# A change to a kernel

A Trainium2 kernel in raw Bass. Each change is traced through the code before it is run; then its result is given, and at the end why.

## The inputs

From the reference program:

~~~python
kernel_name = 'mk_gnn_preln_d1_gnn_r64_4ef14d'
~~~

The reference program's inputs, by name, type and shape:

~~~text
x: float32 [100000, 64]
src: int32 [50000]
dst: int32 [50000]
edge_attr_32: float32 [50000, 32]
L0_gnn_W1: float32 [64, 64]
L0_gnn_b1: float32 [64]
L0_gnn_We1: float32 [32, 64]
L0_gnn_att1: float32 [64]
L0_gnn_bias1: float32 [64]
L0_gnn_W2: float32 [64, 64]
L0_gnn_b2: float32 [64]
L0_gnn_We2: float32 [32, 64]
L0_gnn_att2: float32 [64]
L0_gnn_bias2: float32 [64]
~~~

## The kernel

This version passes the check below. Parts that the changes do not touch are left out, as marked.

~~~python
from contextlib import ExitStack
import concourse.bass as bass
# ... lines 3 to 8 stand in the diff
P = 128
T = 8
D = 64
DE = 32
W = D + DE
NEG_SLOPE = 0.2
EPS = 1e-5
# ... lines 16 to 18 left out
LN_STEPS = 19
SM_STEPS = 7
AG_STEPS = 11
AT_STEPS = 4
def gnn_kernel(nc, x, src, dst, ea, W1, b1, We1, att1, bias1, W2, b2, We2, att2, bias2, out):
# ... lines 24 to 26 left out
    U = C // T
# ... lines 28 to 33 left out
    F = T * D
# ... lines 35 to 43 left out
    with ExitStack() as ctx:
        def sb(name, shape, dt=F32):
            return ctx.enter_context(nc.sbuf_tensor(name, shape, dt))
# ... lines 47 to 67 left out
        iota_p = sb("iota_p", [P, 1])
# ... lines 69 to 77 left out
        w2d = sb("w2d", [P, P])
        w12 = sb("w12", [P, P])
# ... lines 80 to 82 left out
        vecs = sb("vecs", [P, 4])
        vsum = sb("vsum", [P, 1])
        vrep = sb("vrep", [P, P])
        zb = sb("zb", [P, 2])
# ... lines 87 to 94 stand in the diff
        LA = sb("LA", [P, 2, T, DE])
        ST = sb("ST", [P, 2, W, T])
        H1 = sb("H1", [P, 2, T, D])
        ZE = sb("ZE", [P, 2, F])
        TD = sb("TD", [P, 2, 2, F])
        OD = sb("OD", [P, 2, 2 * T, D])
        EL = sb("EL", [P, 2, F])
# ... lines 102 to 108 stand in the diff
        nmr = sb("nmr", [P, 2, 4 * T])
        htd = sb("htd", [P, 2, F])
        hts = sb("hts", [P, 2, F])
        mz = sb("mz", [P, 4, F])
        V = sb("V", [P, W, T])
        RM = sb("RM", [P, W, T])
        h1t = sb("h1t", [P, F])
        tmpf = sb("tmpf", [P, 2, T, D])
        fin = sb("fin", [P, 4, T])
        pT = [ps(f"pT{i}", [P, F]) for i in range(2)]
        pM = ps("pM", [P, F])
        pS = ps("pS", [P, F])
        pY = ps("pY", [P, 2, F])
        pZ = ps("pZ", [P, F])
# ... lines 123 to 129 left out
        xh = sb("xh", [P, D])
        hh = sb("hh", [P, D])
# ... lines 132 to 141 left out
        fixv = sb("fixv", [P, 2, D])
        fixt = sb("fixt", [D, P])
        zfix = sb("zfix", [P, D])
        tailc = sb("tailc", [P, D])
# ... lines 146 to 152 stand in the diff
        names = {}
        class Sems:
# ... lines 155 to 169 left out
        def known(k, n):
            return not isinstance(k, int) or k >= n
# ... lines 172 to 177 left out
        def wait(eng, signal, value, went_on):
            eng.wait_ge(signal, value)
            if not isinstance(value, int):
                eng.sem_inc(went_on, 1)
        block = ctx.enter_context(nc.Block())
        @block.sync
        def _(sp):
            wait(sp, s["pads_set"], 1, s["sp_went_on"])
# ... lines 186 to 200 left out
            for g in range(2):
                q = slice(g * D, (g + 1) * D)
                sp.dma_start(w1d[q, q], W1).then_inc(s["weights_in"], 16)
                sp.dma_start(w2d[q, q], W2).then_inc(s["weights_in"], 16)
                for l, (we_l, att_l) in enumerate(((We1, att1), (We2, att2))):
                    sp.dma_start(attp[q, l, g:g + 1], att_l.rearrange("(p c) -> p c", c=1)).then_inc(s["weights_in"], 16)
# ... lines 207 to 213 stand in the diff
            def load_unit(k, r):
# ... lines 215 to 221 stand in the diff
                                 ).then_inc(s[f"dense_in{r}"], 16)
                    sp.dma_start(X[0:TAILP, r, 3 * T:4 * T, :], x[n0 + DB:N, :].rearrange("(p t) d -> p t d", p=TAILP)
                                 ).then_inc(s[f"dense_in{r}"], 16)
                else:
                    for b in range(2):
                        sp.dma_start(X[:, r, (2 + b) * T:(3 + b) * T, :],
                                     x[bass.ds(n0 + b * DB, DB), :].rearrange("(p t) d -> p t d", p=P)
                                     ).then_inc(s[f"dense_in{r}"], 16)
                if not known(k, 2):
                    wait(sp, s["ea_padded"], 32, s["sp_went_on"])
                else:
                    wait(sp, s["ea_turned"], k - 1, s["sp_went_on"])
                    wait(sp, s["attr_step"], (k - 1) * AT_STEPS, s["sp_went_on"])
                sp.dma_start(EA[:, r, :, :].rearrange("p t f -> p (t f)"),
                             ea_cols[:, bass.ds(k * (T * DE), T * DE)]).then_inc(s[f"ea_in{r}"], 16)
            def turn(k, r):
                if not isinstance(k, int) or k + 1 < U:
                    load_unit(k + 1, 1 - r)
                if not isinstance(k, int) or k < U:
                    wait(sp, s[f"gathered{r}"], gathered(k, r), s["sp_went_on"])
                    sp.dma_start(xd_all[bass.ds(k * P, P), :],
                                 X[:, r, T:2 * T, :].rearrange("p t d -> p (t d)")).then_inc(s[f"xd_saved{r}"], 16)
                    wait(sp, s["el_ready"], k + 1, s["sp_went_on"])
                    sp.dma_start(el_all[bass.ds(k * P, P), :], EL[:, r, :]).then_inc(s[f"el_saved{r}"], 16)
                    wait(sp, s["z_dense_ready"], k + 1, s["sp_went_on"])
# ... lines 247 to 313 left out
            for r in range(2):
                wait(sp, s[f"out_dense_saved{r}"], 32 * ((U + 1 - r) // 2), s["sp_went_on"])
                wait(sp, s[f"state2_saved{r}"], 16 * ((U + 1 - r) // 2), s["sp_went_on"])
            wait(sp, s["out_fixed"], 16, s["sp_went_on"])
        @block.gpsimd
        def _(pool):
            pool.memset(ident[:, :], 0.0).then_inc(s["ident_zero"], 1)
            wait(pool, s["ident_zero"], 1, s["pool_went_on"])
# ... lines 322 to 332 left out
                                        in_offset=None, bounds_check=limit, oob_is_err=False).then_inc(signal, 16)
# ... lines 334 to 340 stand in the diff
                wait(pool, s["gidx_ready"], k + 1, s["pool_went_on"])
                for t in range(2 * T):
                    gather(X[:, r, t, :], x, gidx[:, r, t:t + 1], s[f"gathered{r}"])
            wait(pool, s["gat_i_ready"], 2, s["pool_went_on"])
            turns(pool, 0, 3, U, turn)
            for r in range(2):
                wait(pool, s[f"state_saved{r}"], 16 * ((U + 1 - r) // 2), s["pool_went_on"])
            wait(pool, s["head_idx"], 1, s["pool_went_on"])
            gather(HB[:, :], st_all, smi[:, 0:1], s["head_in"])
            gather(xh[:, :], x, smi[:, 1:2], s["head_in"])
            for r in range(2):
                wait(pool, s[f"z_dense_saved{r}"], 32 * ((U + 1 - r) // 2), s["pool_went_on"])
                wait(pool, s[f"z_edge_saved{r}"], 16 * ((U + 1 - r) // 2), s["pool_went_on"])
            wait(pool, s["zfix_ready"], 1, s["pool_went_on"])
            scatter(z_all, smi[:, 3:4], zfix[:, :], s["z_patched"], U * P * T - 1)
            scatter(z_tab, smi[:, 2:3], zfix[:, :], s["z_fixed"], N - 1)
            wait(pool, s["z_fixed"], 16, s["pool_went_on"])
            gather(tailc[:, :], z_tab, smi[:, 4:5], s["tail_in"])
            gather(zh[:, :], z_tab, smi[:, 1:2], s["zh_in"])
            def turn2(k, r):
                u = (U - 1) - k
                if known(k, 2):
                    wait(pool, s[f"z_scattered{r}"], scattered(k - 2, r), s["pool_went_on"])
# ... lines 364 to 404 left out
        def link(eng, name, ins, also=None, n=1):
            links[name] = links.get(name, 0) + 1
            ins.then_inc(s[name], 1)
            eng.wait_ge(s[name], links[name])
            if also is not None:
                eng.sem_inc(also, n)
        links = {}
        def bc(ap, n):
            return ap.unsqueeze(2).to_broadcast([P, ap.shape[1], n])
        def weave(*chains):
            chains = list(chains)
            while chains:
                for c in list(chains):
                    if next(c, "end") == "end":
                        chains.remove(c)
        def softmax_logits(dve, k, q, n):
# ... lines 421 to 426 left out
            base = n * SM_STEPS
# ... lines 428 to 430 left out
            dve.wait_ge(step, base + 1)
            dve.tensor_tensor(dx[0], m_all[:, a], far[:, a], ALU.add).then_inc(step, 1)
            dve.tensor_tensor(dx[1], L, m, ALU.subtract).then_inc(step, 1)
            dve.tensor_tensor(mx8[:, :], m, Ls, ALU.max).then_inc(step, 1)
            yield
            dve.wait_ge(step, base + 4)
            dve.tensor_tensor(dx[0], dx[0], m, ALU.subtract).then_inc(step, 1)
# ... lines 438 to 444 stand in the diff
            base = n * AG_STEPS
# ... lines 446 to 452 stand in the diff
            dve.wait_ge(step, base + 2)
            dve.scalar_tensor_tensor(out=V[:, 0:D, 0], in0=prev, scalar=EX[:, q, 0:1], in1=V[:, 0:D, 0],
                                     op0=ALU.mult, op1=ALU.add).then_inc(step, 1)
            dve.tensor_tensor(fin[:, 0, :], den_all[:, b], ex[2], ALU.mult).then_inc(step, 1)
            yield
            dve.wait_ge(step, base + 4)
            dve.wait_ge(s["decay_ready"], n + 1)
            before_state()
            dve.tensor_tensor_scan(acc.rearrange("p f t -> p (f t)"), RM[:, 0:D, :].rearrange("p f t -> p (f t)"),
                                   V[:, 0:D, :].rearrange("p f t -> p (f t)"), 0.0, ALU.mult, ALU.add
                                   ).then_inc(step, 1)
            dve.tensor_tensor(fin[:, 0, :], fin[:, 0, :], ex[3], ALU.add).then_inc(step, 1)
            yield
            dve.wait_ge(step, base + 6)
            dve.reciprocal(fin[:, 1, :], fin[:, 0, :]).then_inc(step, 1)
            yield
            dve.wait_ge(step, base + 7)
            dve.tensor_tensor(fin[:, 2, :], ex[2], fin[:, 1, :], ALU.mult).then_inc(step, 1)
            dve.tensor_tensor(fin[:, 3, :], ex[3], fin[:, 1, :], ALU.mult).then_inc(step, 1)
            yield
# ... lines 473 to 479 stand in the diff
        def _(dve):
# ... lines 481 to 504 left out
            link(dve, "setup", dve.tensor_copy(dext[:, 1:C + 1], dst_i[:, :]))
            link(dve, "setup", dve.tensor_copy(dext[:, 0:1], edge_i[:, 0:1]))
            link(dve, "setup", dve.tensor_copy(dext[:, C + 1:C + 2], edge_i[:, 1:2]))
            link(dve, "setup", dve.tensor_copy(gat_i[:, :, 0, :], src_i[:, :].rearrange("p (u t) -> p u t", t=T)))
            link(dve, "setup", dve.tensor_scalar(gat_i[:, :, 1, :], dext[:, 1:C + 1].rearrange("p (u t) -> p u t", t=T),
                              float(N - 1), None, ALU.min), s["gat_i_ready"], 2)
            link(dve, "setup", dve.tensor_tensor(same[:, 0:C], dext[:, 1:C + 1], dext[:, 0:C], ALU.is_equal))
            link(dve, "setup", dve.tensor_tensor(notlast[:, :], dext[:, 1:C + 1], dext[:, 2:C + 2], ALU.is_equal))
            link(dve, "setup", dve.tensor_scalar(eq0[:, :], dext[:, 1:C + 1], dext[:, 1:2], None, ALU.is_equal))
            link(dve, "setup", dve.tensor_copy(sm[:, 0:1], same[:, 0:1]))
            link(dve, "setup", dve.tensor_copy(sm[:, 1:2], eq0[:, C - 1:C]))
            link(dve, "setup", dve.tensor_scalar(lastm[:, :], notlast[:, :], -1.0, 1.0, ALU.mult, ALU.add))
            link(dve, "setup", dve.memset(same[:, 0:1], 0.0))
            link(dve, "setup", dve.tensor_scalar(far[:, :], same[:, 0:C], 1.0, -FAR, ALU.subtract, ALU.mult))
            link(dve, "setup", dve.tensor_scalar(tmpc[:, :], same[:, 1:C + 1], -1.0, 1.0, ALU.mult, ALU.add))
            link(dve, "setup", dve.tensor_scalar(tmpd[:, :], eq0[:, :], sm[:, 0:1], None, ALU.mult))
            link(dve, "setup", dve.tensor_tensor_scan(cnt[:, :], same[:, 0:C], ones[:, 0:1].to_broadcast([P, C]), 0.0,
                                                      ALU.mult, ALU.add))
            link(dve, "setup", dve.reciprocal(rcnt[:, :], cnt[:, :]))
            link(dve, "setup", dve.tensor_scalar(tmpd[:, :], tmpd[:, :], -1.0, 1.0, ALU.mult, ALU.add))
            link(dve, "setup", dve.tensor_tensor(hend[:, :], eq0[:, :], tmpc[:, :], ALU.mult))
            link(dve, "setup", dve.tensor_tensor(tmpd[:, :], tmpd[:, :], lastm[:, :], ALU.mult))
            link(dve, "setup", dve.scalar_tensor_tensor(out=tmpd[:, :], in0=dext[:, 1:C + 1], scalar=SKIP,
                                                        in1=tmpd[:, :], op0=ALU.subtract, op1=ALU.mult))
            link(dve, "setup", dve.tensor_scalar(sca_i[:, :], tmpd[:, :], SKIP, None, ALU.add))
            dve.wait_ge(s["iotas"], 2)
            link(dve, "setup", dve.tensor_tensor(tmpc[:, :], hend[:, :], iota_c[:, :], ALU.mult))
            link(dve, "setup", dve.tensor_reduce(sm[:, 2:3], tmpc[:, :], AX_X, ALU.add))
            link(dve, "setup", dve.tensor_tensor(tmpc[:, :], hend[:, :], lastm[:, :], ALU.mult))
            link(dve, "setup", dve.tensor_reduce(sm[:, 3:4], tmpc[:, :], AX_X, ALU.add))
            link(dve, "setup", dve.tensor_copy(smi[:, 5:6], sm[:, 2:3]))
            link(dve, "setup", dve.tensor_scalar(smi[:, 0:1], smi[:, 5:6], 3, None, ALU.logical_shift_right))
            link(dve, "setup", dve.tensor_copy(sm[:, 4:5], smi[:, 0:1]))
            link(dve, "setup", dve.scalar_tensor_tensor(out=sm[:, 5:6], in0=sm[:, 4:5], scalar=-float(T),
                                                        in1=sm[:, 2:3], op0=ALU.mult, op1=ALU.add))
            link(dve, "setup", dve.tensor_scalar(mask8[:, :], iota_c[:, 0:T], sm[:, 5:6], None, ALU.is_equal))
            link(dve, "setup", dve.scalar_tensor_tensor(out=sm[:, 6:7], in0=sm[:, 4:5], scalar=float(P),
                                                        in1=iota_p[:, :], op0=ALU.mult, op1=ALU.add))
            link(dve, "setup", dve.tensor_copy(smi[:, 0:1], sm[:, 6:7]))
            link(dve, "setup", dve.scalar_tensor_tensor(out=sm[:, 7:8], in0=sm[:, 6:7], scalar=float(T), in1=sm[:, 5:6],
                                     op0=ALU.mult, op1=ALU.add))
            link(dve, "setup", dve.tensor_tensor(sm[:, 8:9], sm[:, 3:4], sm[:, 0:1], ALU.mult))
            link(dve, "setup", dve.scalar_tensor_tensor(out=sm[:, 9:10], in0=dext[:, 1:2], scalar=SKIP,
                                                        in1=sm[:, 8:9], op0=ALU.subtract, op1=ALU.mult))
            link(dve, "setup", dve.tensor_scalar(smi[:, 2:3], sm[:, 9:10], SKIP, None, ALU.add))
            link(dve, "setup", dve.scalar_tensor_tensor(out=sm[:, 9:10], in0=sm[:, 7:8], scalar=SKIP,
                                                        in1=sm[:, 8:9], op0=ALU.subtract, op1=ALU.mult))
            link(dve, "setup", dve.tensor_scalar(smi[:, 3:4], sm[:, 9:10], SKIP, None, ALU.add))
            link(dve, "setup", dve.tensor_scalar(smi[:, 1:2], dext[:, 1:2], float(N - 1), None, ALU.min))
            link(dve, "setup", dve.tensor_scalar(smi[:, 4:5], dext[:, C:C + 1], float(N - 1), None, ALU.min))
            link(dve, "setup", dve.tensor_tensor(sm[:, 10:11], sm[:, 0:1], sm[:, 1:2], ALU.mult))
            link(dve, "setup", dve.tensor_scalar(sm[:, 11:12], sm[:, 10:11], 1.0, -FAR, ALU.subtract, ALU.mult))
            link(dve, "setup", dve.tensor_scalar(sm[:, 12:13], sm[:, 0:1], 1.0, -FAR, ALU.subtract, ALU.mult), s["head_idx"], 1)
# ... lines 558 to 564 left out
            link(dve, "setup", dve.tensor_scalar(zb[:, 0:1], vecs[:, 0:1], 2.0, None, ALU.mult))
            link(dve, "setup", dve.tensor_tensor(cb[:, :], rows[:, 0, :], rows[:, 1, :], ALU.add))
            link(dve, "setup", dve.tensor_tensor(vsum[:, :], vecs[:, 0:1], vecs[:, 1:2], ALU.add))
            link(dve, "setup", dve.tensor_scalar(vrep[:, :], ones[:, :], vsum[:, 0:1], None, ALU.mult), s["weights_made"], 1)
            dve.wait_ge(s["w1_turned"], 1)
# ... lines 570 to 577 stand in the diff
                base = k * AT_STEPS
                Va = V[:, D:W, :]
                dve.wait_ge(s[f"ea_in{r}"], dma_uses(k, r))
                dve.tensor_copy(Va.rearrange("p f t -> p t f"), EA[:, r, :, :]).then_inc(step, 1)
                yield
                dve.wait_ge(step, base + 1)
                dve.scalar_tensor_tensor(out=V[:, D:W, 0], in0=ST[:, 1 - r, D:W, T - 1],
                                         scalar=same[:, bass.ds(k * T, 1)], in1=V[:, D:W, 0],
                                         op0=ALU.mult, op1=ALU.add).then_inc(step, 1)
                yield
                dve.wait_ge(step, base + 2)
                dve.wait_ge(s["mask_spread"], k + 1)
                if known(k, 2):
                    dve.wait_ge(s[f"state_saved{r}"], dma_uses(k - 2, r))
                dve.tensor_tensor_scan(ST[:, r, D:W, :].rearrange("p f t -> p (f t)"),
                                       RM[:, D:W, :].rearrange("p f t -> p (f t)"),
                                       Va.rearrange("p f t -> p (f t)"), 0.0, ALU.mult, ALU.add).then_inc(step, 1)
                yield
                dve.wait_ge(step, base + 3)
                if known(k, 2):
                    dve.wait_ge(s["ea_turned"], k - 1)
# ... lines 599 to 635 stand in the diff
                yield
                dve.wait_ge(step, base + 3)
                dve.scalar_tensor_tensor(out=t[3], in0=t[1], scalar=0.25, in1=t[1],
                                         op0=ALU.mult, op1=ALU.mult).then_inc(step, 1)
                dve.tensor_scalar(t[4], t[2], 1.0 / D, EPS, ALU.mult, ALU.add).then_inc(step, 1)
                dve.tensor_scalar(mean, t[0], 0.5, None, ALU.mult).then_inc(step, 1)
                yield
                dve.wait_ge(step, base + 6)
                dve.tensor_tensor(t[5], t[3], t[4], ALU.add).then_inc(step, 1)
                yield
                dve.wait_ge(step, base + 7)
                dve.tensor_scalar(t[6].bitcast(I32), t[5].bitcast(I32), 1, None,
                                  ALU.logical_shift_right).then_inc(step, 1)
                yield
                dve.wait_ge(step, base + 8)
                dve.tensor_scalar(rs.bitcast(I32), t[6].bitcast(I32), -1.0, RSQRT_MAGIC,
                                  ALU.mult, ALU.add).then_inc(step, 1)
                yield
                n = 9
                for _ in range(3):
                    dve.wait_ge(step, base + n)
                    dve.scalar_tensor_tensor(out=t[0], in0=rs, scalar=-0.5, in1=rs,
                                             op0=ALU.mult, op1=ALU.mult).then_inc(step, 1)
                    yield
                    dve.wait_ge(step, base + n + 1)
                    dve.tensor_tensor(t[1], t[0], t[5], ALU.mult).then_inc(step, 1)
                    yield
                    dve.wait_ge(step, base + n + 2)
                    dve.scalar_tensor_tensor(out=rs, in0=t[1], scalar=1.5, in1=rs,
                                             op0=ALU.add, op1=ALU.mult).then_inc(step, 1)
# ... lines 666 to 672 stand in the diff
            def edge_rows(k, r):
                if known(k, 2):
                    dve.wait_ge(s["hd_turned"], k - 1)
                for side in range(2):
# ... lines 677 to 691 stand in the diff
                    dve.wait_ge(s[f"out_dense_saved{r}"], dma_uses(k - 2, r, 32))
# ... lines 693 to 728 stand in the diff
                    weave(mean1(k - 1, 1 - r))
# ... lines 730 to 750 left out
            def seam(layer, rT):
# ... lines 752 to 780 left out
                if layer == 0:
                    for a, b in ((D, W), (W + 1, W + 2)):
                        link(dve, "seam", dve.scalar_tensor_tensor(out=HS[:, a:b], in0=CS[:, a:b], scalar=sm[:, 0:1],
# ... lines 784 to 812 stand in the diff
                    dve.wait_ge(s["zh_in"], 16)
# ... lines 814 to 817 left out
                link(dve, "seam", dve.tensor_tensor(sm[:, 17:18], sm[:, 16:17], sm[:, 15:16], ALU.subtract))
# ... lines 819 to 825 left out
                link(dve, "seam", dve.tensor_scalar(fixv[:, 0, :], HS[:, 0:D], sm[:, 19:20], None, ALU.mult))
                link(dve, "seam", dve.scalar_tensor_tensor(out=fixv[:, 1, :], in0=node[:, :], scalar=sm[:, 20:21],
                                                           in1=fixv[:, 0, :], op0=ALU.mult, op1=ALU.add))
# ... lines 829 to 835 stand in the diff
                u = (U - 1) - k
                a = bass.ds(u * T, T)
                base = k * (T + 1)
# ... lines 839 to 843 left out
                for n, t in enumerate(reversed(range(T))):
                    prev = ZB[:, r, t + 1, :] if t + 1 < T else (ZB[:, 1 - r, 0, :] if known(k, 1) else tailc[:, :])
                    wait(dve, s["back_step"], base + n + 1, s["dve_went_on"])
# ... lines 847 to 849 left out
                wait(dve, s["back_step"], base + T + 1, s["dve_went_on"])
                dve.sem_inc(s["zd_ready"], 1)
            turns(dve, 0, 3, U, turn2)
# ... lines 853 to 876 stand in the diff
                act.wait_ge(s["soft_step"], n * SM_STEPS + SM_STEPS)
                act.activation(EX[:, q, :], DX[:, q, :], ACT.Exp).then_inc(s["exps_ready"], 1)
                act.wait_ge(s["exps_ready"], n + 1)
                if known(n, 1):
                    act.wait_ge(s["agg_step"], (n - 1) * AG_STEPS + 5)
                act.activation(RM[:, 0:D, 1:T], EX[:, q, 1:T].unsqueeze(1).to_broadcast([P, D, T - 1]),
                               ACT.Copy).then_inc(s["decay_ready"], 1)
# ... lines 884 to 891 left out
            def mask(k):
                if known(k, 1):
                    act.wait_ge(s["attr_step"], (k - 1) * AT_STEPS + 3)
                act.activation(RM[:, D:W, 1:T],
                               same[:, bass.ds(k * T + 1, T - 1)].unsqueeze(1).to_broadcast([P, DE, T - 1]),
                               ACT.Copy).then_inc(s["mask_spread"], 1)
            def dense_rows(k, r, b):
                if b == 0:
                    act.wait_ge(s["stats_step"], k * LN_STEPS + LN_STEPS)
                    if known(k, 2):
                        act.wait_ge(s["dense1_turned"], k - 1)
                for t in range(b * T, (b + 1) * T):
                    c = slice(2 * T + t, 2 * T + t + 1)
                    last = act.activation(HD[:, r, t, :], X[:, r, 2 * T + t, :], ACT.Relu,
                                          bias=nmr[:, r, c], scale=rstd[:, r, c])
                last.then_inc(s["dense0_normed" if b == 0 else "dense_normed"], 1)
            def unit(k, r):
                for b, nm in enumerate(("hs", "hd")):
# ... lines 910 to 916 stand in the diff
                if known(k, 2):
# ... lines 918 to 923 stand in the diff
                for b in range(2):
# ... lines 925 to 927 left out
                    act.activation(htd[:, b, :], pT[1 - b][:, :], ACT.Copy).then_inc(s[f"dense{b}_out"], 1)
                act.wait_ge(s["z_dense_made"], k + 1)
                if known(k, 2):
                    act.wait_ge(s[f"z_dense_saved{r}"], dma_uses(k - 2, r, 32))
# ... lines 932 to 939 stand in the diff
                    act.wait_ge(s["z_edge_made"], k)
                act.activation(h1t[:, :], pT[1][:, :], ACT.Copy).then_inc(s["h1t_ready"], 1)
# ... lines 942 to 944 left out
                act.activation(ZE[:, r, :], pZ[:, :], ACT.Copy).then_inc(s["z_edge_ready"], 1)
            act.wait_ge(s["consts_ready"], 1)
# ... lines 947 to 982 left out
        def _(pe):
            def turned(to, tile, signal):
                for j in range(F // P):
                    last = pe.transpose(to[:, j * P:(j + 1) * P], tile[:, j * P:(j + 1) * P], ident[:, :])
                last.then_inc(signal, 1)
            def flat(ap):
                return ap.rearrange("p t d -> p (t d)")
            def logits(n, q, layer):
                for i, ready in enumerate(("mz_m", "mz_s")):
# ... lines 992 to 994 left out
                    for j in range(T // 2):
                        c = q * 2 * T + i * T + 2 * j
                        for h in range(2):
                            last = pe.matmul(pL[:, c:c + 2], mz[:, 2 * i + h, j * P:(j + 1) * P], attr[:, layer, h, :],
                                             start=(h == 0), stop=(h == 1))
                last.then_inc(s["logits_ready"], 1)
# ... lines 1001 to 1016 stand in the diff
                pe.wait_ge(s["attr_step"], k * AT_STEPS + AT_STEPS)
                pe.wait_ge(s["hs_out"], k + 1)
                for i, tile in enumerate((EA, LA)):
                    tile = flat(tile[:, r, :, :])
                    for j in range(2):
                        last = pe.transpose(pT[0][:, (2 * i + j) * P:(2 * i + j + 1) * P],
                                            tile[:, j * P:(j + 1) * P], ident[:, :])
                last.then_inc(s["ea_turned"], 1)
# ... lines 1025 to 1030 left out
                for j in range(T // 2):
                    last = pe.matmul(pM[:, j * P:(j + 1) * P], we[:, 0, j % 2, :],
                                     EL[:, r, j // 2 * P:(j // 2 + 1) * P], start=False, stop=True,
                                     skip_group_check=True)
                last.then_inc(s["rows_m"], 1)
# ... lines 1036 to 1038 left out
                for j in range(T // 2):
                    last = pe.matmul(pS[:, j * P:(j + 1) * P], we[:, 0, j % 2, :],
                                     EL[:, r, (2 + j // 2) * P:(3 + j // 2) * P], start=False,
                                     stop=True, skip_group_check=True)
                last.then_inc(s["rows_s"], 1)
                pe.wait_ge(s["dense0_normed"], k + 1)
                turned(pT[1], flat(HD[:, r, 0:T, :]), s["dense0_turned"])
                logits(k, r, 0)
                pe.wait_ge(s["dense_normed"], k + 1)
                turned(pT[0], flat(HD[:, r, T:2 * T, :]), s["dense1_turned"])
                if known(k, 1):
                    pe.wait_ge(s["z_dense_ready"], k)
# ... lines 1051 to 1058 stand in the diff
                if turns_ahead:
                    pe.wait_ge(s["dense0_out"], k + 2)
                turned(pT[1], flat(H1[:, r, :, :]), s["h1_turned"])
                pe.wait_ge(s["h1t_ready"], k + 1)
# ... lines 1063 to 1070 stand in the diff
                    unit(k, r)
                if known(k, 1):
                    edges(k - 1, 1 - r, not isinstance(k, int) or k < U)
# ... lines 1074 to 1076 left out
            def seam(layer):
                pe.wait_ge(s["tails_ready"], layer + 1)
                for i, c in enumerate((14, 11, 10)):
                    last = pe.transpose(pS[0:1, i * P:(i + 1) * P], sm[:, c:c + 1], ident[:, :])
                last.then_inc(s["rows_turned"], 1)
                pe.transpose(pT[0][0:W + 2, 0:P], TS[:, :], ident[:, :]).then_inc(s["tails_turned"], 1)
# ... lines 1083 to 1090 left out
                pe.transpose(pS[:, 3 * P:3 * P + 1], row[:, 1, 0:P], ident[0:1, 0:1]).then_inc(s["carries_turned"], 1)
# ... lines 1092 to 1102 left out
                for h in range(2):
                    last = pe.matmul(pL[:, 4 * T:4 * T + 1], srz[:, h, :], attr[0:D, layer, h, 0:1],
# ... lines 1105 to 1112 left out
            def turn3(k, r):
# ... lines 1114 to 1118 left out
                for j in range(T // 2):
# ... lines 1120 to 1122 left out
                    last = pe.matmul(pM[:, c], we[:, 1, j % 2, :], EL[:, r, j // 2 * P:(j // 2 + 1) * P],
# ... lines 1124 to 1126 left out
                for j in range(T // 2):
                    c = slice(j * P, (j + 1) * P)
                    pe.matmul(pS[:, c], zd[:, c], ident2[:, :], start=True, stop=False)
                    last = pe.matmul(pS[:, c], we[:, 1, j % 2, :], EL[:, r, (2 + j // 2) * P:(3 + j // 2) * P],
# ... lines 1131 to 1153 left out
~~~

## The check

Each version is built for the chip and then run in the instruction-level simulator with its race detector on. The run must end, and the outputs must be finite and agree with the reference within bounds. A version can fail by a data race, a semaphore race, a deadlock, NaN or inf, wrong values, a read of memory that it has not written, or a refusal by the build. The simulator fills memory that was never written with NaN and refuses most reads of bytes that still belong to an earlier tile.

## Change 1, to the kernel above

~~~diff
--- before.py
+++ after.py
@@ -3,6 +3,7 @@
 from concourse import mybir
 F32 = mybir.dt.float32
 I32 = mybir.dt.int32
+BF16 = mybir.dt.bfloat16
 ALU = mybir.AluOpType
 ACT = mybir.ActivationFunctionType
 AX_X = mybir.AxisListType.X
@@ -87,8 +88,12 @@
         rows = sb("rows", [P, 2, D])
         cb = sb("cb", [P, D])
         ones = sb("ones", [P, P])
+        ones_h = sb("ones_h", [P, P], BF16)
+        cb3 = sb("cb3", [P, F], BF16)
+        part = sb("part", [P, 3, D], BF16)
+        rest = sb("rest", [P, 3, D])
+        third = sb("third", [P, 3])
         X = sb("X", [P, 2, 4 * T, D])
-        XC = sb("XC", [P, 2, 2 * T, D])
         H = sb("H", [P, 2, 2 * T, D])
         HD = sb("HD", [P, 2, 2 * T, D])
         EA = sb("EA", [P, 2, T, DE])
@@ -102,7 +107,7 @@
         DX = sb("DX", [P, 2, 4 * T])
         EX = sb("EX", [P, 2, 4 * T])
         stats = sb("stats", [P, 4 * T, 6])
-        lnb = sb("lnb", [P, 2, 8, 2 * T])
+        lnb = sb("lnb", [P, 8, 4 * T])
         meanb = sb("meanb", [P, 2, 4 * T])
         mx8 = sb("mx8", [P, T])
         rstd = sb("rstd", [P, 2, 4 * T])
@@ -146,7 +151,6 @@
         ZS = sb("ZS", [P, 2, T, D])
         ZD = sb("ZD", [P, 2, T, D])
         XR = sb("XR", [P, 2, T, D])
-        XRC = sb("XRC", [P, 2, T, D])
         OE = sb("OE", [P, 2, T, D])
         ZL = sb("ZL", [P, 2, T, D])
         ZB = sb("ZB", [P, 2, T, D])
@@ -207,7 +211,7 @@
                     for v in range(2):
                         q2 = slice(v * D + g * DE, v * D + (g + 1) * DE)
                         sp.dma_start(we[q2, l, v, q], we_l).then_inc(s["weights_in"], 16)
-                for c, v in enumerate((b1, bias1, b2)):
+                for c, v in enumerate((b1, bias1, bias2)):
                     sp.dma_start(vecs[q, c:c + 1], v.rearrange("(p c) -> p c", c=1)).then_inc(s["weights_in"], 16)
             for c, v in enumerate((b2, bias2)):
                 sp.dma_start(rows[:, c, :], v.rearrange("(p c) -> p c", p=1).to_broadcast([P, D])).then_inc(s["weights_in"], 16)
@@ -215,7 +219,7 @@
                 if known(k, 2):
                     wait(sp, s["dense_stats"], k - 1, s["sp_went_on"])
                     wait(sp, s["dense_normed"], k - 1, s["sp_went_on"])
-                    wait(sp, s["xc_ready"], k - 1, s["sp_went_on"])
+                    wait(sp, s["out_dense_done"], k - 1, s["sp_went_on"])
                 n0 = k * (2 * DB)
                 if isinstance(k, int) and k == U - 1:
                     sp.dma_start(X[:, r, 2 * T:3 * T, :], x[n0:n0 + DB, :].rearrange("(p t) d -> p t d", p=P)
@@ -334,7 +338,7 @@
             def turn(k, r):
                 if known(k, 2):
                     wait(pool, s["stats_read"], k - 1, s["pool_went_on"])
-                    wait(pool, s["edges_step"], (k - 1) * 6, s["pool_went_on"])
+                    wait(pool, s["edges_step"], (k - 1) * 4, s["pool_went_on"])
                     wait(pool, s[f"xd_saved{r}"], dma_uses(k - 2, r), s["pool_went_on"])
                 pool.tensor_copy(gidx[:, r, :], gat_i[:, bass.ds(k, 1), :, :].rearrange("p u s t -> p (u s t)")
                                  ).then_inc(s["gidx_ready"], 1)
@@ -438,7 +442,7 @@
             dve.tensor_tensor(dx[2], m, mx8[:, :], ALU.subtract).then_inc(step, 1)
             dve.tensor_tensor(dx[3], Ls, mx8[:, :], ALU.subtract).then_inc(step, 1)
             yield
-        def aggregate(dve, k, q, n, hs, hd, before_state):
+        def aggregate(dve, k, q, n, hs, hd, relu, before_state):
             b = bass.ds(k * T + 1, T)
             ex = [EX[:, q, i * T:(i + 1) * T] for i in range(4)]
             step = s["agg_step"]
@@ -446,7 +450,12 @@
             acc = ST[:, q, 0:D, :]
             prev = ST[:, 1 - q, 0:D, T - 1]
             dve.wait_ge(s["exps_ready"], n + 1)
-            dve.tensor_tensor(V[:, 0:D, :].rearrange("p f t -> p t f"), hs, bc(ex[1], D), ALU.mult).then_inc(step, 1)
+            if relu:
+                dve.scalar_tensor_tensor(out=V[:, 0:D, :].rearrange("p f t -> p t f"), in0=hs, scalar=0.0,
+                                         in1=bc(ex[1], D), op0=ALU.max, op1=ALU.mult).then_inc(step, 1)
+            else:
+                dve.tensor_tensor(V[:, 0:D, :].rearrange("p f t -> p t f"), hs, bc(ex[1], D), ALU.mult
+                                  ).then_inc(step, 1)
             dve.tensor_tensor_scan(den_all[:, b], ex[0], ex[1], den_all[:, bass.ds(k * T, 1)],
                                    ALU.mult, ALU.add).then_inc(step, 1)
             yield
@@ -473,7 +482,11 @@
             dve.wait_ge(step, base + 9)
             dve.tensor_tensor(tmpf[:, 0, :, :], acc.rearrange("p f t -> p t f"), bc(fin[:, 2, :], D),
                               ALU.mult).then_inc(step, 1)
-            dve.tensor_tensor(tmpf[:, 1, :, :], hd, bc(fin[:, 3, :], D), ALU.mult).then_inc(step, 1)
+            if relu:
+                dve.scalar_tensor_tensor(out=tmpf[:, 1, :, :], in0=hd, scalar=0.0, in1=bc(fin[:, 3, :], D),
+                                         op0=ALU.max, op1=ALU.mult).then_inc(step, 1)
+            else:
+                dve.tensor_tensor(tmpf[:, 1, :, :], hd, bc(fin[:, 3, :], D), ALU.mult).then_inc(step, 1)
             yield
             dve.wait_ge(step, base + 11)
         @block.vector
@@ -570,8 +583,20 @@
             link(dve, "setup", dve.tensor_copy(w1t[:, :], pT[0][:, 0:P]), s["w1t_ready"], 1)
             dve.wait_ge(s["w12_made"], 1)
             link(dve, "setup", dve.tensor_copy(w12[:, :], pT[1][:, 0:P]))
-            link(dve, "setup", dve.tensor_scalar(zb[:, 1:2], pM[:, 0:1], vecs[:, 2:3], 2.0, ALU.add, ALU.mult))
-            link(dve, "setup", dve.tensor_tensor(cb[:, :], cb[:, :], pS[:, 0:D], ALU.add), s["consts_ready"], 1)
+            link(dve, "setup", dve.tensor_scalar(zb[:, 1:2], vecs[:, 2:3], -2.0, None, ALU.mult))
+            link(dve, "setup", dve.tensor_tensor(cb[:, :], cb[:, :], pS[:, 0:D], ALU.add))
+            for i in range(3):
+                left = cb[:, :] if i == 0 else rest[:, i - 1, :]
+                link(dve, "setup", dve.tensor_copy(part[:, i, :], left))
+                link(dve, "setup", dve.tensor_tensor(rest[:, i, :], left, part[:, i, :], ALU.subtract))
+                link(dve, "setup", dve.tensor_scalar(third[:, i:i + 1], iota_p[:, :], float(i), None, ALU.is_equal))
+                link(dve, "setup", dve.tensor_scalar(part[:, i, :], part[:, i, :], third[:, i:i + 1], None, ALU.mult))
+            link(dve, "setup", dve.tensor_tensor(part[:, 0, :], part[:, 0, :], part[:, 1, :], ALU.add))
+            link(dve, "setup", dve.tensor_tensor(part[:, 0, :], part[:, 0, :], part[:, 2, :], ALU.add))
+            link(dve, "setup", dve.tensor_copy(ones_h[:, :], ones[:, :]))
+            link(dve, "setup", dve.tensor_copy(cb3[:, :].rearrange("p (a d) -> p a d", d=D),
+                                               part[:, 0, :].unsqueeze(1).to_broadcast([P, T, D])),
+                 s["consts_ready"], 1)
             dve.wait_ge(s["consts_ready"], 1)
             def edge_attrs(k, r):
                 step = s["attr_step"]
@@ -599,37 +624,23 @@
                 dve.tensor_tensor(LA[:, r, :, :], ST[:, r, D:W, :].rearrange("p f t -> p t f"),
                                   bc(rcnt[:, bass.ds(k * T, T)], DE), ALU.mult).then_inc(step, 1)
                 yield
-            def edge_stats(k, r):
+            def row_stats(k, r):
                 dve.wait_ge(s[f"gathered{r}"], gathered(k, r))
                 for t in range(2 * T):
                     last = dve.bn_stats(stats[:, t, :], X[:, r, t, :])
                 last.then_inc(s["stats_read"], 1)
-                dve.wait_ge(s["stats_read"], k + 1)
-            def dense_stats(k, r):
                 dve.wait_ge(s[f"dense_in{r}"], dma_uses(k, r, 32))
                 for t in range(2 * T, 4 * T):
                     last = dve.bn_stats(stats[:, t, :], X[:, r, t, :])
-                    if t + 1 < 4 * T:
-                        yield
                 last.then_inc(s["dense_stats"], 1)
-                yield
-            def dense_out_terms(k, r):
-                if known(k, 2):
-                    dve.wait_ge(s["out_dense_done"], k - 1)
-                for b in range(2):
-                    c = slice(b * T, (b + 1) * T)
-                    last = dve.tensor_tensor(XC[:, r, c, :], X[:, r, (2 + b) * T:(3 + b) * T, :],
-                                             cb[:, :].unsqueeze(1).to_broadcast([P, T, D]), ALU.add)
-                    if b == 0:
-                        yield
-                last.then_inc(s["xc_ready"], 1)
-                yield
-            def norm_chain(k, r, tiles, step, buf):
+                dve.wait_ge(s["dense_stats"], k + 1)
+            def norm_chain(k, r):
                 base = k * LN_STEPS
-                me, ve, mo, vo = (stats[:, tiles, c] for c in (1, 2, 4, 5))
-                t = [lnb[:, buf, i, :] for i in range(7)]
-                rs = rstd[:, r, tiles]
-                mean = meanb[:, r, tiles]
+                step = s["stats_step"]
+                me, ve, mo, vo = (stats[:, :, c] for c in (1, 2, 4, 5))
+                t = [lnb[:, i, :] for i in range(7)]
+                rs = rstd[:, r, :]
+                mean = meanb[:, r, :]
                 dve.tensor_tensor(t[0], me, mo, ALU.add).then_inc(step, 1)
                 dve.tensor_tensor(t[1], me, mo, ALU.subtract).then_inc(step, 1)
                 dve.tensor_tensor(t[2], ve, vo, ALU.add).then_inc(step, 1)
@@ -666,7 +677,7 @@
                     yield
                     n += 3
                 dve.wait_ge(step, base + n)
-                dve.scalar_tensor_tensor(out=nmr[:, r, tiles], in0=mean, scalar=-1.0,
+                dve.scalar_tensor_tensor(out=nmr[:, r, :], in0=mean, scalar=-1.0,
                                          in1=rs, op0=ALU.mult, op1=ALU.mult).then_inc(step, 1)
                 assert n + 1 == LN_STEPS
                 yield
@@ -677,15 +688,12 @@
                     c = slice(side * T, (side + 1) * T)
                     h = H[:, r, c, :]
                     step = s["edges_step"]
-                    base = k * 6 + side * 3
+                    base = k * 4 + side * 2
                     dve.tensor_tensor(h, X[:, r, c, :], bc(meanb[:, r, c], D), ALU.subtract).then_inc(step, 1)
                     yield
                     dve.wait_ge(step, base + 1)
                     dve.tensor_tensor(h, h, bc(rstd[:, r, c], D), ALU.mult).then_inc(step, 1)
                     yield
-                    dve.wait_ge(step, base + 2)
-                    dve.tensor_scalar(h, h, 0.0, None, ALU.max).then_inc(step, 1)
-                    yield
             def out_dense(k, r):
                 dve.wait_ge(s["z_dense_ready"], k + 1)
                 if known(k, 2):
@@ -693,36 +701,32 @@
                 for b in range(2):
                     c = slice(b * T, (b + 1) * T)
                     last = dve.tensor_tensor(OD[:, r, c, :].rearrange("p t d -> p (t d)"),
-                                             XC[:, r, c, :].rearrange("p t d -> p (t d)"), TD[:, r, b, :], ALU.add)
+                                             X[:, r, (2 + b) * T:(3 + b) * T, :].rearrange("p t d -> p (t d)"),
+                                             TD[:, r, b, :], ALU.add)
                     if b == 0:
                         yield
                 last.then_inc(s["out_dense_done"], 1)
                 yield
             def mean1(k, r):
-                yield from aggregate(dve, k, r, k, H[:, r, 0:T, :], H[:, r, T:2 * T, :], lambda: None)
+                yield from aggregate(dve, k, r, k, H[:, r, 0:T, :], H[:, r, T:2 * T, :], True, lambda: None)
                 if known(k, 2):
                     dve.wait_ge(s["h1_turned"], k - 1)
                 dve.tensor_tensor(H1[:, r, :, :], tmpf[:, 0, :, :], tmpf[:, 1, :, :], ALU.add
                                   ).then_inc(s["h1_ready"], 1)
                 yield
-            def last_softmax(k, r):
-                if known(k, 1):
+            def last_unit(k, r):
+                if known(k, 1):
+                    yield from out_dense(k - 1, 1 - r)
                     yield from softmax_logits(dve, k - 1, 1 - r, k - 1)
-            def dense_ends(k, r):
-                yield from dense_out_terms(k, r)
-                if known(k, 1):
-                    yield from out_dense(k - 1, 1 - r)
             def turn(k, r):
                 if not isinstance(k, int) or k < U:
-                    edge_stats(k, r)
-                    weave(norm_chain(k, r, slice(0, 2 * T), s["edge_stats_step"], 1), dense_stats(k, r))
-                    dve.wait_ge(s["dense_stats"], k + 1)
-                    dve.wait_ge(s["edge_stats_step"], k * LN_STEPS + LN_STEPS)
-                    weave(norm_chain(k, r, slice(2 * T, 4 * T), s["stats_step"], 0), edge_rows(k, r),
-                          last_softmax(k, r))
-                    weave(edge_attrs(k, r), dense_ends(k, r))
+                    row_stats(k, r)
+                    weave(norm_chain(k, r), edge_attrs(k, r), last_unit(k, r))
+                    dve.wait_ge(s["stats_step"], k * LN_STEPS + LN_STEPS)
                     if known(k, 1):
-                        weave(mean1(k - 1, 1 - r))
+                        weave(edge_rows(k, r), mean1(k - 1, 1 - r))
+                    else:
+                        weave(edge_rows(k, r))
                 else:
                     weave(softmax_logits(dve, k - 1, 1 - r, k - 1))
                     weave(out_dense(k - 1, 1 - r))
@@ -784,29 +788,29 @@
                                                                    in1=HS[:, a:b], op0=ALU.mult, op1=ALU.add))
                     link(dve, "seam", dve.reciprocal(sm[:, 21:22], HS[:, W + 1:W + 2]))
                     link(dve, "seam", dve.tensor_scalar(loopm[:, :], HS[:, D:W], sm[:, 21:22], None, ALU.mult))
-                    mean = lnb[:, 0, 0, 0:1]
+                    mean = lnb[:, 0, 0:1]
                     link(dve, "seam", dve.bn_stats(stats[:, 0, :], xh[:, :]))
-                    link(dve, "seam", dve.tensor_tensor(lnb[:, 0, 0, 0:1], stats[:, 0, 1:2], stats[:, 0, 4:5], ALU.add))
-                    link(dve, "seam", dve.tensor_tensor(lnb[:, 0, 1, 0:1], stats[:, 0, 1:2], stats[:, 0, 4:5], ALU.subtract))
-                    link(dve, "seam", dve.tensor_tensor(lnb[:, 0, 2, 0:1], stats[:, 0, 2:3], stats[:, 0, 5:6], ALU.add))
-                    link(dve, "seam", dve.scalar_tensor_tensor(out=lnb[:, 0, 3, 0:1], in0=lnb[:, 0, 1, 0:1], scalar=0.25, in1=lnb[:, 0, 1, 0:1],
+                    link(dve, "seam", dve.tensor_tensor(lnb[:, 0, 0:1], stats[:, 0, 1:2], stats[:, 0, 4:5], ALU.add))
+                    link(dve, "seam", dve.tensor_tensor(lnb[:, 1, 0:1], stats[:, 0, 1:2], stats[:, 0, 4:5], ALU.subtract))
+                    link(dve, "seam", dve.tensor_tensor(lnb[:, 2, 0:1], stats[:, 0, 2:3], stats[:, 0, 5:6], ALU.add))
+                    link(dve, "seam", dve.scalar_tensor_tensor(out=lnb[:, 3, 0:1], in0=lnb[:, 1, 0:1], scalar=0.25, in1=lnb[:, 1, 0:1],
                                              op0=ALU.mult, op1=ALU.mult))
-                    link(dve, "seam", dve.tensor_scalar(lnb[:, 0, 4, 0:1], lnb[:, 0, 2, 0:1], 1.0 / D, EPS, ALU.mult, ALU.add))
-                    link(dve, "seam", dve.tensor_scalar(lnb[:, 0, 7, 0:1], mean, 0.5, None, ALU.mult))
-                    v = lnb[:, 0, 5, 0:1]
-                    y = lnb[:, 0, 6, 0:1]
-                    link(dve, "seam", dve.tensor_tensor(v, lnb[:, 0, 3, 0:1], lnb[:, 0, 4, 0:1], ALU.add))
+                    link(dve, "seam", dve.tensor_scalar(lnb[:, 4, 0:1], lnb[:, 2, 0:1], 1.0 / D, EPS, ALU.mult, ALU.add))
+                    link(dve, "seam", dve.tensor_scalar(lnb[:, 7, 0:1], mean, 0.5, None, ALU.mult))
+                    v = lnb[:, 5, 0:1]
+                    y = lnb[:, 6, 0:1]
+                    link(dve, "seam", dve.tensor_tensor(v, lnb[:, 3, 0:1], lnb[:, 4, 0:1], ALU.add))
                     link(dve, "seam", dve.tensor_scalar(y.bitcast(I32), v.bitcast(I32), 1, None,
                                                         ALU.logical_shift_right))
                     link(dve, "seam", dve.tensor_scalar(y.bitcast(I32), y.bitcast(I32), -1.0, RSQRT_MAGIC,
                                                         ALU.mult, ALU.add))
                     for _ in range(3):
-                        link(dve, "seam", dve.scalar_tensor_tensor(out=lnb[:, 0, 0, 0:1], in0=y, scalar=-0.5, in1=y,
+                        link(dve, "seam", dve.scalar_tensor_tensor(out=lnb[:, 0, 0:1], in0=y, scalar=-0.5, in1=y,
                                                                    op0=ALU.mult, op1=ALU.mult))
-                        link(dve, "seam", dve.tensor_tensor(lnb[:, 0, 1, 0:1], lnb[:, 0, 0, 0:1], v, ALU.mult))
-                        link(dve, "seam", dve.scalar_tensor_tensor(out=y, in0=lnb[:, 0, 1, 0:1], scalar=1.5, in1=y,
+                        link(dve, "seam", dve.tensor_tensor(lnb[:, 1, 0:1], lnb[:, 0, 0:1], v, ALU.mult))
+                        link(dve, "seam", dve.scalar_tensor_tensor(out=y, in0=lnb[:, 1, 0:1], scalar=1.5, in1=y,
                                                                    op0=ALU.add, op1=ALU.mult))
-                    link(dve, "seam", dve.tensor_scalar(hh[:, :], xh[:, :], lnb[:, 0, 7, 0:1], y, ALU.subtract, ALU.mult))
+                    link(dve, "seam", dve.tensor_scalar(hh[:, :], xh[:, :], lnb[:, 7, 0:1], y, ALU.subtract, ALU.mult))
                     link(dve, "seam", dve.tensor_scalar(hh[:, :], hh[:, :], 0.0, None, ALU.max))
                 node = hh if layer == 0 else zh
                 if layer == 1:
@@ -829,7 +833,7 @@
             seam(0, 0)
             dve.sem_inc(s["fixv_ready"], 1)
             dve.wait_ge(s["zfix_made"], 1)
-            link(dve, "seam", dve.tensor_copy(zfix[:, :], pM[:, 0:D]), s["zfix_ready"], 1)
+            link(dve, "seam", dve.tensor_tensor(zfix[:, :], pM[:, 0:D], cb[:, :], ALU.add), s["zfix_ready"], 1)
             link(dve, "seam", dve.memset(m_all[:, 0:1], FAR))
             dve.wait_ge(s["tail_in"], 16)
             def turn2(k, r):
@@ -853,24 +857,21 @@
             def turn3(k, r):
                 n = k + U
                 dve.wait_ge(s[f"dst2_in{r}"], dma_uses(k, r, 48))
-                dve.tensor_tensor(XRC[:, r, :, :], XR[:, r, :, :], cb[:, :].unsqueeze(1).to_broadcast([P, T, D]),
-                                  ALU.add).then_inc(s["xrc_ready"], 1)
                 weave(softmax_logits(dve, k, r, n))
                 def before_state():
                     if known(k, 2):
                         dve.wait_ge(s[f"state2_saved{r}"], dma_uses(k - 2, r))
-                weave(aggregate(dve, k, r, n, ZS[:, r, :, :], ZD[:, r, :, :], before_state))
+                weave(aggregate(dve, k, r, n, ZS[:, r, :, :], ZD[:, r, :, :], False, before_state))
                 dve.tensor_tensor(tmpf[:, 0, :, :], tmpf[:, 0, :, :], tmpf[:, 1, :, :], ALU.add
                                   ).then_inc(s["mean2_ready"], 1)
                 dve.wait_ge(s["mean2_ready"], k + 1)
                 if known(k, 2):
                     dve.wait_ge(s[f"out_scattered{r}"], scattered(k - 2, r))
-                dve.tensor_tensor(OE[:, r, :, :], tmpf[:, 0, :, :], XRC[:, r, :, :], ALU.add
+                dve.tensor_tensor(OE[:, r, :, :], tmpf[:, 0, :, :], XR[:, r, :, :], ALU.add
                                   ).then_inc(s["agg2_done"], 1)
             turns(dve, 0, 3, U, turn3)
             seam(1, 0)
-            link(dve, "seam", dve.tensor_tensor(zfix[:, :], fixv[:, 1, :], cb[:, :], ALU.add))
-            dve.tensor_tensor(zfix[:, :], zfix[:, :], xh[:, :], ALU.add).then_inc(s["outfix_ready"], 1)
+            dve.tensor_tensor(zfix[:, :], fixv[:, 1, :], xh[:, :], ALU.add).then_inc(s["outfix_ready"], 1)
         @block.scalar
         def _(act):
             def exps(k, q, n):
@@ -910,7 +911,7 @@
                     act.wait_ge(s[f"{nm}_turned"], k + 1)
                     if known(k, 1):
                         act.wait_ge(s["rows_s"], k)
-                    act.activation(hts[:, b, :], pT[b][:, :], ACT.Copy).then_inc(s[f"{nm}_out"], 1)
+                    act.activation(hts[:, b, :], pT[b][:, :], ACT.Relu).then_inc(s[f"{nm}_out"], 1)
                 if known(k, 1):
                     exps(k - 1, 1 - r, k - 1)
                 act.wait_ge(s["ea_turned"], k + 1)
@@ -918,6 +919,8 @@
                     act.wait_ge(s[f"el_saved{r}"], dma_uses(k - 2, r))
                     act.wait_ge(s["rows_s"], k - 1)
                 act.activation(EL[:, r, :], pT[0][:, :], ACT.Copy).then_inc(s["el_ready"], 1)
+                if not isinstance(k, int) or k + 1 < U:
+                    mask(k + 1)
                 dense_rows(k, r, 0)
                 leaky_rows(k, 0, "mz_m", "mz_s")
                 dense_rows(k, r, 1)
@@ -932,8 +935,6 @@
                     act.wait_ge(s["out_dense_done"], k - 1)
                 act.activation(TD[:, r, :, :].rearrange("p b f -> p (b f)"), pY[:, :, :].rearrange("p b f -> p (b f)"),
                                ACT.Copy).then_inc(s["z_dense_ready"], 1)
-                if not isinstance(k, int) or k + 1 < U:
-                    mask(k + 1)
             def edges_out(k, r):
                 act.wait_ge(s["h1_turned"], k + 1)
                 if known(k, 1):
@@ -1001,16 +1002,15 @@
             pe.wait_ge(s["weights_made"], 1)
             pe.transpose(pT[0][:, 0:P], w1d[:, :], ident[:, :]).then_inc(s["w1_turned"], 1)
             pe.wait_ge(s["w1t_ready"], 1)
-            pe.matmul(pM[:, 0:1], w2d[:, :], vsum[:, :], start=True, stop=True)
             pe.matmul(pS[:, 0:D], vrep[0:D, :], w2d[0:D, 0:D], start=True, stop=True)
             pe.matmul(pT[1][:, 0:P], w1t[:, :], w2d[:, :], start=True, stop=True).then_inc(s["w12_made"], 1)
             pe.wait_ge(s["consts_ready"], 1)
             def unit(k, r):
-                pe.wait_ge(s["edges_step"], k * 6 + 3)
+                pe.wait_ge(s["edges_step"], k * 4 + 2)
                 if known(k, 1):
                     pe.wait_ge(s["dense1_out"], k)
                 turned(pT[0], flat(H[:, r, 0:T, :]), s["hs_turned"])
-                pe.wait_ge(s["edges_step"], k * 6 + 6)
+                pe.wait_ge(s["edges_step"], k * 4 + 4)
                 if known(k, 2):
                     pe.wait_ge(s["h1t_ready"], k - 1)
                 turned(pT[1], flat(H[:, r, T:2 * T, :]), s["hd_turned"])
@@ -1051,8 +1051,10 @@
                 for b in range(2):
                     pe.wait_ge(s[f"dense{b}_out"], k + 1)
                     for j in range(T // 2):
-                        last = pe.matmul(pY[:, b, j * P:(j + 1) * P], htd[:, b, j * P:(j + 1) * P], w12[:, :],
-                                         start=True, stop=True)
+                        pe.matmul(pY[:, b, j * P:(j + 1) * P], htd[:, b, j * P:(j + 1) * P], w12[:, :],
+                                  start=(j == 0), stop=True, skip_group_check=True)
+                    last = pe.matmul(pY[:, b, :], ones_h[:, :], cb3[:, :], start=False, stop=True,
+                                     skip_group_check=True)
                 last.then_inc(s["z_dense_made"], 1)
             def edges(k, r, turns_ahead):
                 pe.wait_ge(s["h1_ready"], k + 1)
@@ -1063,8 +1065,9 @@
                 if known(k, 1):
                     pe.wait_ge(s["z_edge_ready"], k)
                 for j in range(T // 2):
-                    last = pe.matmul(pZ[:, j * P:(j + 1) * P], h1t[:, j * P:(j + 1) * P], w12[:, :],
-                                     start=True, stop=True)
+                    pe.matmul(pZ[:, j * P:(j + 1) * P], h1t[:, j * P:(j + 1) * P], w12[:, :],
+                              start=(j == 0), stop=True, skip_group_check=True)
+                last = pe.matmul(pZ[:, :], ones_h[:, :], cb3[:, :], start=False, stop=True, skip_group_check=True)
                 last.then_inc(s["z_edge_made"], 1)
             def turn(k, r):
                 if not isinstance(k, int) or k < U:
~~~

### Trace

1. Hunks in order.
- `BF16` alias.
- New SBUF: `ones_h`, `cb3`, `part`, `rest`, `third`. `XC` and `XRC` go.
- `lnb` becomes `[P, 8, 4 * T]`.
- The third `vecs` column is loaded from `bias2` instead of `b2`.
- `load_unit` waits on `out_dense_done` instead of `xc_ready`.
- The pool wait on `edges_step` uses 4 per unit instead of 6.
- `aggregate` gets `relu`, which applies the max inside the multiply.
- Setup: `zb[:, 1:2]` is `-2 * vecs[:, 2:3]`, and `cb` is split into three bf16 parts in `cb3`.
- Statistics are merged into `row_stats` and one `norm_chain`.
- `edge_rows` loses its max step.
- `out_dense` reads `X`. `last_unit` holds `out_dense` and the softmax.
- Vector `turn` is reordered: `edge_rows(k, r)` is now woven with `mean1(k - 1, 1 - r)`.
- Seam indices into `lnb`, `zfix` plus `cb`, and `turn3` without `XRC`.
- Scalar engine: Relu on `hts`, and `mask(k + 1)` moves earlier.
- PE: the `pM` setup matmul goes, `edges_step` thresholds change, and bias matmuls are added into `pY` and `pZ`.

2. Bias algebra. `cb` is b2 + bias2 + (b1+bias1)·W2. z now carries `cb` once, so a sum of two z rows carries it twice. The layer-2 logit needs 2·(cb − bias2), which is the carried 2·cb plus `-2.0 * bias2`, and that is the new `zb[:, 1:2]`. Output rows need z + bias2, which is what z with `cb` gives. The aggregate divides by its own denominator (`fin[:, 2]`, `fin[:, 3]`), so a constant passes through unchanged. `zfix` adds `cb` to `pM`. This agrees.

3. Are the three bf16 parts right? For i = 0, `part` takes round(cb), `rest` takes the remainder, and only then is `part` multiplied by `third`, which is 1 on partition i alone. Parts 1 and 2 follow from `rest`. The adds join rows with disjoint support. `ones_h` contracted over 128 partitions sums the three, so nearly full fp32 precision returns. `iota_p` is written before `dve.wait_ge(s["iotas"], 2)`, which precedes these lines. `cb3` is published by `consts_ready`, on which PE waits. Operands are both bf16 in SBUF, with output fp32 in PSUM.

4. Does the bias matmul accumulate properly? In `pY[:, b, :]`, 512 fp32 fill one bank. `start=(j == 0)` clears the bank's bits; j = 1, 2, 3 write other columns whose bits are clear and so overwrite; the last matmul has `start=False` over 512 set columns and adds. The Trainium skill's PSUM page describes exactly this: flag only the first, disjoint columns. `pZ` follows the same pattern. The signal sits on the bias matmul, the last issued, and matmuls complete in program order. Correct.

5. Removed waits. `xc_ready` guarded refilling of dense `X`. Now `out_dense` reads `X`, and `load_unit(k)` waits `out_dense_done >= k - 1`, so unit k−2 has been read. Can the later signal lock the loader? The load of k+1 needs `out_dense_done >= k`, made in the second weave round of vector turn k. Up to there turn k needs `dense_in` and `ea_in` of unit k (loaded in SP turn k−1) and `z_dense_ready >= k`. None of these needs the load of k+1, so no cycle appears here.

6. Moved `mask(k + 1)`. It waits `attr_step >= 4k + 3`. The preceding `ea_turned >= k + 1` already implies 4k + 4, so this wait adds nothing.

7. `edges_step` counts. Each side now makes 2 increments, 4 per unit; PE waits 4k+2 and 4k+4, the pool 4(k−1). The numbers fit. The relu is restored in `hts` and in `aggregate`; its max precedes a positive factor, so values are kept.

8. The new weave. Question: can `mean1(k - 1)` be issued before `edge_rows(k)` has finished? `weave` takes one `next` from each chain per round, and the vector engine executes that emitted order.
- Turn 0: `weave(edge_rows(0))` alone; `edges_step` reaches 4.
- Turn 1, round 1, first chain: the subtract for side 0, `edges_step` to 5, then `yield`.
- Round 1, second chain: `mean1(0)` enters `aggregate` with n = 0, and its first wait before any yield is `dve.wait_ge(s["exps_ready"], n + 1)`, that is 1.
- The multiply for side 0, which would give 6, is emitted only in round 2, after this wait.

9. Who raises `exps_ready` to 1? The softmax exponential of unit 0, `.then_inc(s["exps_ready"], 1)` in `exps`. The printed call is `exps(k - 1, 1 - r, k - 1)` in the scalar engine's `unit`, at k = 1, and it stands after the loop over `("hs", "hd")` with `act.wait_ge(s[f"{nm}_turned"], k + 1)`, that is `hs_turned >= 2` and `hd_turned >= 2`.

10. Who raises `hs_turned` to 2? PE `unit(1)`, which begins with `pe.wait_ge(s["edges_step"], k * 4 + 2)`, that is 6. The count stands at 5. `hd_turned` would need 8.
The circle is: vector waits for `exps_ready` 1; scalar waits for `hs_turned` 2; PE waits for `edges_step` 6; vector must issue the multiply behind its own wait.

11. Could something else break it? The vector queue is in order, so round 2 cannot overtake. Only `edge_rows` increments `edges_step`. In the old order `edge_rows(k)` was woven with `norm_chain` and the softmax and finished before `weave(mean1(...))` began, so the exponentials could follow. Scalar lines of its outer turn are left out, but an additional `exps` call for unit 0 there would raise `exps_ready` twice for one unit. U is not printed; the cycle needs a unit 1, which the two-slot rotation and the many `known(k, 2)` guards presuppose.

12. Remaining places. `softmax_logits(k - 1)` in `last_unit` needs PE and scalar unit k−1, whose edge rows were issued one turn earlier; no cycle there. The single `lnb` is reused only after the vector wait on the full `stats_step`. `stats` is rewritten after that same wait. The seam indices fit `[P, 8, 4 * T]`.

13. Weighing. Arithmetic, PSUM flags and buffer reuse hold. The weave in turn 1 closes a three-engine wait cycle independent of timing. The forecast is a deadlock at unit 1.

Verdict before the run: it deadlocks (chance of passing: 4 in 100).

### Result

The version deadlocked.

~~~text
DeadlockException: Deadlock detected!
simulate(): machine quiescent with 11 timeline(s) still parked — deadlock:
  Core 0: DVE waits for ACT, ACT waits for PE, PE waits for DVE.
  The program has branches, so an instruction said to be still to come may never run.
  Core 0: DVE is stuck at I-1922 (TensorScalarPtr, kernel.py:454): exps_ready (Sem178) is 0 and must be >= 1. ACT I-3676 (Activation, kernel.py:879) would add 1, but comes 4 instructions after I-3670, where ACT is stuck; 9 more instructions would add to it.
  Core 0: ACT is stuck at I-3670 (EventSemaphore, just before kernel.py:914): hs_turned (Sem199) is 1 and must be >= 2. PE I-4285 (Matmult, kernel.py:987) would add 1, but comes 4 instructions after I-4281, where PE is stuck; 5 more instructions would add to it.
  Core 0: PE is stuck at I-4281 (EventSemaphore, just before kernel.py:987): edges_step (Sem154) is 5 and must be >= 6. DVE I-1925 (TensorTensor, kernel.py:695) would add 1, but comes 2 instructions after I-1922, where DVE is stuck; 22 more instructions 
~~~

## Trying a fix

Steps 8 to 10 found it: DVE stands at `exps_ready` 0, ACT at `hs_turned` 1, PE at `edges_step` 5. `exps(k - 1)` needs nothing of unit k's transposes; issuing it before the `hs`/`hd` loop breaks the circle and keeps the new weave.

~~~diff
--- before.py
+++ after.py
@@ -908,4 +908,6 @@
                 last.then_inc(s["dense0_normed" if b == 0 else "dense_normed"], 1)
             def unit(k, r):
+                if known(k, 1):
+                    exps(k - 1, 1 - r, k - 1)
                 for b, nm in enumerate(("hs", "hd")):
                     act.wait_ge(s[f"{nm}_turned"], k + 1)
@@ -913,6 +915,4 @@
                         act.wait_ge(s["rows_s"], k)
                     act.activation(hts[:, b, :], pT[b][:, :], ACT.Relu).then_inc(s[f"{nm}_out"], 1)
-                if known(k, 1):
-                    exps(k - 1, 1 - r, k - 1)
                 act.wait_ge(s["ea_turned"], k + 1)
                 if known(k, 2):
~~~

At unit 1 `exps(0)` waits only for `soft_step` 7, which `last_unit` raises before the weave, so `exps_ready` rises and the multiply takes `edges_step` to 6. Counts and space stay unchanged. The new risk is an ordering that `exps_ready` used to carry from the later place; the printed buffers have their own waits. A left-out wait on the removed `xrc_ready` could still lock layer 2, so some doubt remains. Chance of passing: 83 in 100.

The patched version passed the check.

The pass confirms that `exps` could leave its old place without a race or wrong values there; the patched version was not run on a chip. This cures the fault and keeps the weave. The `hts` copies now queue behind the exponentials. Finishing `edge_rows` before `mean1` would also cut the circle, but undo the interleaving. "waits only for `soft_step` 7" is too narrow: `exps(0)` also waits for `exps_ready` 1, which it raises itself. The doubt about `xrc_ready` guessed at left-out lines.

## Why change 1 failed

The Trainium skill's PSUM page says that the ScalarE and VectorE queues are strict FIFO, so a wait at the head of one woven chain also holds back the other chain's later steps. Before the change, `edge_rows(k, r)` was woven without `mean1` and was issued whole before `weave(mean1(k - 1, 1 - r))`, so the edge rows that PE's `unit(k, r)` needs did not stand behind that wait. A chip would hang too, since no schedule lets the multiply pass the wait (not run).

The trace in hindsight. The forecast was right. Step 8 decided it by running the weave's first round; steps 9 and 10 closed the circle. The list in step 5 of what turn k needs leaves out `gathered{r}`, whose printed waits do not need the load of k+1 either. It also leaves out the wait of `out_dense(k - 1, 1 - r)` on `out_dense_saved`, for the store of unit k−3, which stands in left-out lines.

Step 11 rested on left-out lines: the scalar engine's outer turn and the value of U. The message settles both for this case, since no exponential of unit 0 came ahead of the parked scalar wait of unit 1.

The patched version keeps the bias matmuls, the `out_dense_done` wait in `load_unit`, the earlier `mask(k + 1)` and the new weave. Its pass agrees with the conclusions of steps 2 to 7 for the simulator.

To carry over. When two generators are newly woven on one in-order engine, check whether a wait in one needs another engine's work that itself needs a step of the other issued behind that wait. Follow that producer's own queue to the waits standing ahead of it.
